# A change to a kernel

A Trainium2 kernel in Tile for eight cores. Each change is traced through the code before it is run; then its result is given, and at the end why.

## The inputs

From the reference program:

~~~python
kernel_name = 'mk_flamingo_gated_d1_seqx_r4_ca9f71'
~~~

The reference program's inputs, by name, type and shape, before any split over the cores:

~~~text
x: bfloat16 [4, 512, 256]
ctx_512: bfloat16 [4, 1601, 128]
g_xattn: bfloat16 [1]
g_ffn: bfloat16 [1]
L0_xattn_Wk: bfloat16 [256, 256]
L0_xattn_bk: bfloat16 [256]
L0_xattn_Wq: bfloat16 [256, 256]
L0_xattn_bq: bfloat16 [256]
L0_xattn_Wv: bfloat16 [256, 256]
L0_xattn_bv: bfloat16 [256]
L0_xattn_Wck: bfloat16 [128, 256]
L0_xattn_bck: bfloat16 [256]
L0_xattn_Wcq: bfloat16 [256, 256]
L0_xattn_bcq: bfloat16 [256]
L0_xattn_Wcv: bfloat16 [128, 256]
L0_xattn_bcv: bfloat16 [256]
L0_xattn_Wp: bfloat16 [256, 256]
L0_xattn_bp: bfloat16 [256]
L0_ffn_sg: bfloat16 [704, 256]
L0_ffn_su: bfloat16 [704, 256]
L0_ffn_sd: bfloat16 [256, 704]
L0_ffn_rg: bfloat16 [7, 704, 256]
L0_ffn_ru: bfloat16 [7, 704, 256]
L0_ffn_rd: bfloat16 [7, 256, 704]
L0_ffn_wr: bfloat16 [7, 256]
L0_ffn_rb: bfloat16 [7]
~~~

## The kernel

This version passes the check below.

~~~python
from concourse import mybir
import concourse.bass as bass
from concourse.masks import make_identity
from concourse.kernels.custom_comms.mesh import tile_mesh_allgather_device
BF = mybir.dt.bfloat16
F32 = mybir.dt.float32
F16 = mybir.dt.float16
U32 = mybir.dt.uint32
I32 = mybir.dt.int32
AF = mybir.ActivationFunctionType
OP = mybir.AluOpType
PSUM = bass.MemoryType.PSUM
T = 512
C = 256
CC = 128
S = 1601
NCH = 13
SP = NCH * 128
NEG = -1.0e30
S_LOW, S_HIGH = 1.0e-25, 1.0e30
I = 704
E = 7
EPS = 1e-5
WIDE = 272
MOFF = [0, 128, 256, 384, 512, 576]
def input_shard_spec():
    b = ("core_a", "core_b")
    return {"x": (b, None, None), "ctx_512": (b, None, None)}
def kernel(tc, ins, outs):
    nc = tc.nc
    v, sc, gp, te, sy = nc.vector, nc.scalar, nc.gpsimd, nc.tensor, nc.sync
    x = ins["x"][0]
    ctx = ins["ctx_512"][0]
    W = {k[9:]: a[:] for k, a in ins.items() if k.startswith("L0_xattn_")}
    Fw = {k[7:]: a[:] for k, a in ins.items() if k.startswith("L0_ffn_")}
    out = outs[0][:]
    par_v = nc.vector.partition_id() % 2
    import contextlib
    with contextlib.ExitStack() as st:
        def pool(name, bufs, space=None):
            kw = {"space": space} if space else {}
            return st.enter_context(tc.tile_pool(name=name, bufs=bufs, **kw))
        cp = pool("const", 1)
        wp = pool("work", 2)
        pp = pool("probs", 4)
        hp = pool("hid", 4)
        psS = pool("psS", 2, PSUM)
        psV = pool("psV", 1, PSUM)
        psG = pool("psG", 2, PSUM)
        psD = pool("psD", 1, PSUM)
        def ct(shape, dt, name):
            return cp.tile(shape, dt, name=name)
        flow = []
        def run(gen):
            for _ in gen:
                pass
        made = {}
        def once(shape, dt, name):
            if name not in made:
                made[name] = ct(shape, dt, name)
            return made[name]
        xp = ct([128, 2, 2, C], BF, "xp")
        sy.dma_start(out=xp[:], in_=x.rearrange("(a p two) c -> p a two c", two=2, p=128))
        ctxT = ct([128, 1, SP], BF, "ctxT")
        sy.dma_start(out=ctxT[:, :, 0:1600], in_=ctx[0:1600, :], transpose=True)
        v.memset(ctxT[:, :, 1600:SP], 0.0)
        sy.dma_start(out=ctxT[:, 0, 1600:1601], in_=ctx[1600:1601, :].rearrange("a c -> c a"))
        xa = ct([128, 4, C], BF, "xa")
        sy.dma_start(out=xa[:], in_=x.rearrange("(a p) c -> p a c", p=128))
        def load_w(eng, name, k):
            t = ct([128, k, C], BF, "w_" + name)
            eng.dma_start(out=t[:], in_=W[name].rearrange("(k p) o -> p k o", p=128))
            return t
        bcol = ct([128, 4, 2], BF, "bcol")
        def load_b(eng, i, n):
            eng.dma_start(out=bcol[:, i, :], in_=W[n].rearrange("(k p) -> p k", p=128))
        Wck = load_w(sc, "Wck", 1)
        Wcq = load_w(sc, "Wcq", 2)
        load_b(sc, 0, "bcq")
        Wcv = load_w(sc, "Wcv", 1)
        Wk = load_w(sy, "Wk", 2)
        Wv = load_w(sy, "Wv", 2)
        Wq = load_w(sy, "Wq", 2)
        Wp = load_w(sy, "Wp", 2)
        brow = ct([128, C], BF, "brow")
        gts = ct([128, 2], BF, "gts")
        rbb = ct([128, E], BF, "rbb")
        wr = ct([128, C], BF, "wr")
        identf = ct([128, 128], F32, "identf")
        ident = ct([128, 128], F16, "ident")
        half = ct([128, 4], F32, "halfc")
        hm = ct([128, 8, 1], F16, "hm")
        hmf = ct([128, 8], F32, "hmf")
        m2 = ct([128, 2, 64], BF, "m2")
        mask = ct([128, 1, 64], BF, "mask")
        Vc = ct([128, NCH, 16, 17], F16, "Vc")
        Vs = ct([128, 4, 16, 17], F16, "Vs")
        pz = ct([128, 8, 128], BF, "pz")
        bcolf = ct([128, 4, 2], F32, "bcolf")
        xo = ct([128, 2, C], BF, "xo")
        ho = ct([128, 2, C], F16, "ho")
        hoT = ct([128, 2, 256], F16, "hoT")
        KcT = ct([128, 2, SP], F16, "KcT")
        Qc = ct([128, 2, 2, 8, 128], F16, "Qc")
        Qs = ct([128, 2, 2, 8, 128], F16, "Qs")
        gT, uT, dT = [], [], []
        for e in range(E + 1):
            g_s = Fw["sg"] if e == 0 else Fw["rg"][e - 1]
            u_s = Fw["su"] if e == 0 else Fw["ru"][e - 1]
            d_s = Fw["sd"] if e == 0 else Fw["rd"][e - 1]
            g = ct([128, 2, I], BF, f"gT{e}")
            u = ct([128, 2, I], BF, f"uT{e}")
            d = ct([128, 5, C], BF, f"dT{e}")
            sy.dma_start(out=g[:], in_=g_s, transpose=True)
            sy.dma_start(out=u[:], in_=u_s, transpose=True)
            sy.dma_start(out=d[:, 0:5, :], in_=d_s[:, 0:640], transpose=True)
            if e == 0:
                dlast = ct([128, E + 1, C], BF, "dlast")
                sy.dma_start(out=dlast[:, 0:1, :], in_=d_s[:, 576:704], transpose=True)
            if e == 1:
                sy.dma_start(out=dlast[:, 1:E + 1, :].rearrange("p e c -> p (e c)").unsqueeze(1),
                             in_=Fw["rd"].rearrange("e c i -> (e c) i")[:, 576:704], transpose=True)
            gT.append(g)
            uT.append(u)
            dT.append(d)
        def rstd_of(var, n):
            r = wp.tile([128, n], F32, name="rstd")
            ve = wp.tile([128, n], F32, name="ve")
            v.tensor_scalar(ve[:], var, EPS, None, OP.add)
            gp.tensor_tensor(r[:], ve[:], half[:, 0:n], OP.pow)
            return r
        def stats(mv, i, src):
            bs = wp.tile([128, 6], F32, name="bs")
            v.bn_stats(bs[:], src)
            v.bn_aggr(mv[:, i, :], bs[:])
        def centre(dst, src, i, mv, r):
            v.tensor_scalar(dst[:, i, :], src[:, i, :], mv[:, i, 0:1], r[:, i:i + 1],
                            OP.subtract, OP.mult)
        def mask_heads(eng, Q, g, a, qb, h0, h1):
            n = h1 - h0
            return eng.tensor_tensor(Q[:, g, a, h0:h1], qb[:, a:a + 1, :].to_broadcast([128, n, 128]),
                              hm[:, h0:h1].to_broadcast([128, n, 128]), OP.mult)
        deferred = []
        def queries(Q, Wx, bi, g):
            ps = psG.tile([128, 512], F32, name="psq", tag="gu")
            for k in range(2):
                te.matmul(ps[:, 0:256], lhsT=Wx[:, k, 128 * g:128 * g + 128], rhs=hoT[:, k, :],
                          start=(k == 0), stop=(k == 1))
            qb = ct([128, 2, 128], F16, f"qb{bi}{g}")
            v.tensor_scalar(qb[:, 0], ps[:, 0:128], bcolf[:, bi, g:g + 1], None, OP.add)
            mask_heads(v, Q, g, 0, qb, 0, 4)
            if Q is Qc and g == 0:
                mask_heads(v, Q, g, 0, qb, 4, 6)
                for h in range(6, 8):
                    sc.activation(Q[:, g, 0, h, :], ps[:, 0:128], AF.Identity, scale=hmf[:, h:h + 1],
                                  bias=bhm[:, h:h + 1])
            else:
                mask_heads(gp, Q, g, 0, qb, 4, 8)
            v.tensor_scalar(qb[:, 1], ps[:, 128:256], bcolf[:, bi, g:g + 1], None, OP.add)
            deferred.append((Q, g, qb))
        def value_pair(j, eng):
            ps = psG.tile([128, 512], F32, name="psv", tag="gu")
            n = min(2, NCH - j)
            for i in range(n):
                te.matmul(ps[:, 256 * i:256 * i + 256], lhsT=ctxT[:, 0, 128 * (j + i):128 * (j + i) + 128],
                          rhs=Wcv[:, 0, :], start=True, stop=True)
            r = 65 if j == 12 else 128
            src = ps[0:r, 0:256 * n].rearrange("p (j h d) -> p (j h) d", j=n, h=16)
            dst = Vc[0:r, j:j + n, :, 0:16].rearrange("p j h d -> p (j h) d")
            if eng is sc:
                sc.copy(dst, src)
            else:
                eng.tensor_copy(dst, src)
        ET = mybir.EngineType
        by_hand = tc.manual_schedule(engines={ET.DVE, ET.PE, ET.Pool, ET.Activation})
        by_hand.__enter__()
        make_identity(nc, identf[:])
        gp.memset(hmf[:], 1.0)
        gp.affine_select(out=hmf[:], in_=hmf[:], compare_op=OP.is_ge, fill=0.0, base=0,
                         pattern=[[-16, 8]], channel_multiplier=1)
        gp.affine_select(out=hmf[:], in_=hmf[:], compare_op=OP.is_ge, fill=0.0, base=15,
                         pattern=[[16, 8]], channel_multiplier=-1)
        v.memset(half[:], -0.5)
        v.memset(m2[:], 1.0)
        gp.affine_select(out=m2[:], in_=m2[:], compare_op=OP.is_ge, fill=0.0, base=0,
                         pattern=[[1, 2], [2, 64]], channel_multiplier=-1)
        v.memset(Vc[:, 0:12, :, 16:17], 1.0)
        v.memset(Vc[:, 12, :, :], 0.0)
        v.memset(Vc[0:65, 12, :, 16:17], 1.0)
        v.memset(Vs[:, :, :, 16:17], 1.0)
        v.tensor_copy(ident[:], identf[:])
        v.tensor_copy(hm[:, :, 0], hmf[:])
        v.memset(pz[:], 0.0)
        gp.memset(wr[:], 0.0)
        for i, n in enumerate(("bq", "bv", "bcv")):
            load_b(gp, 1 + i, n)
        def cross_keys0(j):
            ps = psS.tile([128, 1024], F32, name="psk0", tag="s")
            n = min(1024, SP - j)
            for i in range(0, n, 512):
                w = min(512, n - i)
                te.matmul(ps[:, i:i + w], lhsT=Wck[:, 0, 0:128],
                          rhs=ctxT[:, 0, j + i:j + i + w], start=True, stop=True)
            sc.copy(KcT[:, 0, j:j + n], ps[:, 0:n])
        cross_keys0(0)
        cross_keys0(1024)
        mvo = ct([128, 2, 2], F32, "mvo")
        for i in range(2):
            stats(mvo, i, xp[:, i, bass.ds(par_v, 1), :].rearrange("p o c -> p (o c)"))
        ro = rstd_of(mvo[:, :, 1], 2)
        v.tensor_copy(xo[:].unsqueeze(2), xp[:, :, bass.ds(par_v, 1), :])
        v.tensor_copy(bcolf[:, 0:1], bcol[:, 0:1])
        bhm = ct([128, 8], F32, "bhm")
        v.tensor_scalar(bhm[:], hmf[:], bcolf[:, 0, 0:1], None, OP.mult)
        gp.dma_start(out=brow[:], in_=W["bp"].partition_broadcast(128))
        gp.dma_start(out=gts[:, 0:1], in_=ins["g_xattn"][:].partition_broadcast(128))
        gp.dma_start(out=gts[:, 1:2], in_=ins["g_ffn"][:].partition_broadcast(128))
        gp.dma_start(out=rbb[:], in_=Fw["rb"].partition_broadcast(128))
        gp.dma_start(out=wr[0:E, :], in_=Fw["wr"])
        for i in range(2):
            centre(ho, xo, i, mvo, ro)
        value_pair(0, sc)
        pts = [psD.tile([128, 1024], F16, name="pt0", tag="d"), psV.tile([128, 1024], F16, name="pt1", tag="pv")]
        for i in range(2):
            for k in range(2):
                te.transpose(pts[k][:, 128 * i:128 * i + 128], ho[:, i, 128 * k:128 * k + 128], ident[:])
        mva = ct([128, 4, 2], F32, "mva")
        for k in range(2):
            v.tensor_copy(hoT[:, k, :], pts[k][:, 0:256])
        queries(Qc, Wcq, 0, 0)
        value_pair(2, sc)
        for i in range(4):
            stats(mva, i, xa[:, i, :])
        ra = rstd_of(mva[:, :, 1], 4)
        v.tensor_copy(mask[:], m2[:, bass.ds(par_v, 1), :])
        mk = ct([128, 2, 128], BF, "mk")
        identb = ct([128, 128], BF, "identb")
        ones = ct([128, 128], BF, "ones")
        iota8 = ct([128, 8], F32, "iota8")
        KsT = ct([128, 2, 512], F16, "KsT")
        haT = ct([128, 2, 512], F16, "haT")
        tg = ct([128, 2], F32, "tg")
        tgq = ct([128, 1], F32, "tgq")
        tgh = ct([128, 1], F32, "tgh")
        xb = ct([128, 2, C], F32, "xb")
        wrT = ct([128, 2, 8], F32, "wrT")
        def self_keys(g):
            ps = psG.tile([128, 512], F32, name="psks", tag="gu")
            for k in range(2):
                te.matmul(ps[:], lhsT=Wk[:, k, 128 * g:128 * g + 128], rhs=haT[:, k, :],
                          start=(k == 0), stop=(k == 1))
            v.tensor_copy(KsT[:, g, :], ps[:])
        def keys1(j, eng):
            ps = psG.tile([128, 512], F32, name="psk1", tag="gu")
            w = min(512, SP - j)
            te.matmul(ps[:, 0:w], lhsT=Wck[:, 0, 128:256], rhs=ctxT[:, 0, j:j + w], start=True, stop=True)
            eng.tensor_copy(KcT[:, 1, j:j + w], ps[:, 0:w])
        def setup():
            ha = ct([128, 4, C], F16, "ha")
            value_pair(4, v)
            yield
            for i in range(4):
                centre(ha, xa, i, mva, ra)
            value_pair(6, v)
            yield
            v.tensor_copy(bcolf[:, 1:4], bcol[:, 1:4])
            value_pair(8, v)
            yield
            for k in range(2):
                pt = psG.tile([128, 1024], F16, name="pt", tag="gu")
                for i in range(4):
                    te.transpose(pt[:, 128 * i:128 * i + 128], ha[:, i, 128 * k:128 * k + 128], ident[:])
                v.tensor_copy(haT[:, k, :], pt[:, 0:512])
                yield
            queries(Qs, Wq, 1, 0)
            yield
            self_keys(0)
            yield
            value_pair(10, v)
            yield
            value_pair(12, v)
            yield
            for j in range(4):
                ps = psG.tile([128, 512], F32, name="psvs", tag="gu")
                for k in range(2):
                    te.matmul(ps[:, 0:256], lhsT=haT[:, k, 128 * j:128 * j + 128], rhs=Wv[:, k, :],
                              start=(k == 0), stop=(k == 1))
                v.tensor_copy(Vs[:, j, :, 0:16], ps[:, 0:256].rearrange("p (h d) -> p h d", h=16))
                if j % 2:
                    yield
            keys1(0, v)
            yield
            queries(Qc, Wcq, 0, 1)
            yield
            keys1(512, v)
            yield
            queries(Qs, Wq, 1, 1)
            yield
            keys1(1024, v)
            yield
            keys1(1536, v)
            self_keys(1)
            yield
            for Q, g, qb in deferred:
                mask_heads(gp, Q, g, 1, qb, 0, 8)
            v.memset(ones[:], 1.0)
            v.memset(mk[:, 0, 64:128], 0.0)
            v.memset(mk[:, 1, 0:64], NEG)
            v.tensor_scalar(mk[:, 0, 0:64], mask[:, 0, :], 1.0, -NEG, OP.subtract, OP.mult)
            v.tensor_copy(mk[:, 1, 64:128], mk[:, 0, 0:64])
            v.tensor_copy(identb[:], identf[:])
            gp.iota(iota8[:], pattern=[[1, 8]], base=0, channel_multiplier=0,
                    allow_small_or_imprecise_dtypes=True)
            sc.activation(tg[:], gts[:], AF.Tanh)
            v.tensor_scalar(tgq[:], tg[:, 1:2], 0.25, None, OP.mult)
            v.tensor_scalar(tgh[:], tg[:, 1:2], 0.5, None, OP.mult)
            bvs = ct([128, 2, 1], F16, "bvs")
            v.tensor_tensor(bvs[:], bcolf[:, 2, :].unsqueeze(2), bcolf[:, 3, :].unsqueeze(2), OP.add)
            bvr = ct([128, 2, 128], F16, "bvr")
            v.tensor_copy(bvr[:], bvs[:].to_broadcast([128, 2, 128]))
            wrf = ct([128, C], F32, "wrf")
            v.tensor_copy(wrf[:], wr[:])
            yield
            yield
            psb = psD.tile([128, 512], F32, name="psb", tag="d")
            for k in range(2):
                te.matmul(psb[:, 0:256], lhsT=bvr[:, k, :], rhs=Wp[:, k, :], start=(k == 0), stop=(k == 1))
            bpf = ct([128, C], F32, "bpf")
            v.tensor_tensor(bpf[:], psb[:, 0:256], brow[:], OP.add)
            for a in range(2):
                v.scalar_tensor_tensor(xb[:, a, :], bpf[:], tg[:, 0:1], xo[:, a, :], OP.mult, OP.add)
            v.memset(dlast[0:64], 0.0)
            yield
            pt = psD.tile([128, 512], F32, name="ptw", tag="d")
            for k in range(2):
                te.transpose(pt[:, 128 * k:128 * k + 128], wrf[:, 128 * k:128 * k + 128], identf[:])
            v.tensor_copy(wrT[:], pt[:, 0:256].rearrange("p (k t) -> p k t", k=2)[:, :, 0:8])
        def attention(between, finish):
            todo = []
            for a in range(2):
                for g in range(2):
                    blocks = [(0, j) for j in range(NCH)]
                    blocks[11:11] = [(1, j) for j in range(2 * a + 2)]
                    todo += [(a, g, s, j, i == 0, i == len(blocks) - 1) for i, (s, j) in enumerate(blocks)]
            fifo = []
            pvs = {}
            oks = {}
            yTs = {0: [], 1: []}
            for n in range(len(todo) + 2):
                if n < len(todo):
                    a, g, s, j, _, _ = todo[n]
                    K, Q = (KcT, Qc) if s == 0 else (KsT, Qs)
                    part = s == 1 and j == 2 * a + 1
                    diag = s == 1 and j >= 2 * a
                    ps = psS.tile([128, 1024], F32, name="pss", tag="s")
                    if part:
                        te.matmul(ps[:, 0:512], lhsT=K[:, g, 128 * j:128 * j + 128],
                                  rhs=Q[:, g, a, :, 64:128], start=True, stop=True)
                        P = pz
                        sc.activation(P[:, :, 64:128], ps[:, 0:512].rearrange("p (h q) -> p h q", h=8),
                                      AF.Exp, scale=0.25)
                        v.tensor_tensor(P[:, :, 64:128], P[:, :, 64:128], mask[:].to_broadcast([128, 8, 64]), OP.mult)
                    else:
                        for i in range(2):
                            te.matmul(ps[:, 512 * i:512 * i + 512], lhsT=K[:, g, 128 * j:128 * j + 128],
                                      rhs=Q[:, g, a, 4 * i:4 * i + 4, :], start=True, stop=True)
                        P = pp.tile([128, 8, 128], BF, name="P")
                        sc.activation(P[:], ps[:].rearrange("p (h q) -> p h q", h=8), AF.Exp, scale=0.25)
                        if diag:
                            v.tensor_tensor(P[:, :, 0:64], P[:, :, 0:64], mask[:].to_broadcast([128, 8, 64]), OP.mult)
                    fifo.append(P)
                if n >= 2:
                    a, g, s, j, first, last = todo[n - 2]
                    V = Vc if s == 0 else Vs
                    P = fifo.pop(0)
                    if first:
                        pvs[g] = psV.tile([128, 512], F32, name="pv", tag="pv")
                    pvv = pvs[g][:, 0:272].rearrange("p (s h d) -> p s h d", s=2, h=8)
                    for h in range(8):
                        te.matmul(pvv[:, s, h, :], lhsT=P[:, h, :], rhs=V[:, j, 8 * g + h, :],
                                  start=(first and h == 0), stop=(last and h == 7), skip_group_check=True)
                    if last:
                        rc = wp.tile([128, 2, 8, 1], F32, name="rc")
                        v.reciprocal(rc[:], pvv[:, :, :, 16:17])
                        end = a == 1 and g == 1
                        tr = normalise(a, g, pvv, rc, yTs[a], *((psV, "pv", sc) if end else ()))
                        next(tr)
                        sums = wp.tile([128, 2, 8, 1], F32, name="sums")
                        v.tensor_copy(sums[:], pvv[:, :, :, 16:17])
                        if g == 0:
                            oks[a] = wp.tile([128, 2], F32, name="ok")
                        sm = wp.tile([128, 2, 8, 1], F32, name="sm")
                        v.tensor_scalar(sm[:], sums[:], S_LOW, None, OP.is_gt)
                        v.scalar_tensor_tensor(sm[:], sums[:], S_HIGH, sm[:], OP.is_lt, OP.mult)
                        v.tensor_reduce(oks[a][:, g:g + 1], sm[:].rearrange("p s h o -> p (s h o)"),
                                        mybir.AxisListType.X, OP.min)
                        flow.append(tr)
                        if g == 1:
                            flow.append(finish(a, yTs[a], oks[a]))
                if n < len(todo) + 1:
                    between(n)
        def flag_of(a, ok):
            okb = wp.tile([128, 2], BF, name="okb")
            v.tensor_copy(okb[:], ok[:])
            ps = psG.tile([128, 512], F32, name="psok", tag="gu")
            te.matmul(ps[:, 0:2], lhsT=ones[:], rhs=okb[:], start=True, stop=True)
            bad = ct([128, 2], I32, f"bad{a}")
            v.tensor_scalar(bad[:], ps[:, 0:2], 127.5, None, OP.is_lt)
            v.tensor_tensor(bad[:, 0:1], bad[:, 0:1], bad[:, 1:2], OP.max)
            return bad
        def normalise(a, g, pvv, rc, yT, pool=psD, tag="d", eng=None):
                yt = wp.tile([128, 2, 8, 16], F32, name="yt")
                v.tensor_tensor(yt[:], pvv[:, :, :, 0:16], rc[:].to_broadcast([128, 2, 8, 16]), OP.mult)
                y = wp.tile([128, 8, 16], F16, name="y")
                v.tensor_tensor(y[:], yt[:, 0], yt[:, 1], OP.add)
                yield
                yield
                pt = pool.tile([128, 1024], F16, name="pty", tag=tag)
                te.transpose(pt[:, 0:128], y[:].rearrange("p h d -> p (h d)"), ident[:])
                if len(yT) == g:
                    yT.append(ct([128, 128], F16, f"yT{a}{g}"))
                if eng is sc:
                    sc.copy(yT[g][:], pt[:, 0:128])
                    yield
                else:
                    v.tensor_copy(yT[g][:], pt[:, 0:128])
        def safe_attention(a, yT):
            nself = 128 * (2 * a + 2)
            mb_ = wp.tile([128, 2, 512], F32, name="mb")
            gp.memset(mb_[:], 0.0)
            gp.affine_select(out=mb_[:], in_=mb_[:], compare_op=OP.is_ge, fill=NEG, base=256 * a,
                             pattern=[[1, 2], [-1, 512]], channel_multiplier=2)
            mq = wp.tile([128, 1, 512], F32, name="mq")
            v.tensor_copy(mq[:], mb_[:, bass.ds(par_v, 1), :])
            for g in range(2):
                mx = wp.tile([128, 2, 8, 4], F32, name="mx")
                v.memset(mx[:], 3.0 * NEG)
                for h in range(8):
                    for c, j in enumerate(range(0, 1600, 512)):
                        n = min(512, S - j)
                        ps = psG.tile([128, 512], F32, name="psm", tag="gu")
                        te.matmul(ps[:, 0:n], lhsT=Qc[:, g, a, h, :], rhs=KcT[:, g, j:j + n], start=True, stop=True)
                        v.tensor_reduce(mx[:, 0, h, c:c + 1], ps[:, 0:n], mybir.AxisListType.X, OP.max)
                    ps = psG.tile([128, 512], F32, name="psm", tag="gu")
                    te.matmul(ps[:, 0:nself], lhsT=Qs[:, g, a, h, :], rhs=KsT[:, g, 0:nself], start=True, stop=True)
                    ms = wp.tile([128, 512], F32, name="ms")
                    v.tensor_tensor(ms[:, 0:nself], ps[:, 0:nself], mq[:, 0, 0:nself], OP.add)
                    v.tensor_reduce(mx[:, 1, h, 0:1], ms[:, 0:nself], mybir.AxisListType.X, OP.max)
                m = wp.tile([128, 2, 8], F32, name="m")
                v.tensor_reduce(m[:], mx[:], mybir.AxisListType.X, OP.max)
                md = wp.tile([128, 2, 8, 128], BF, name="md")
                for s in range(2):
                    for h in range(8):
                        v.tensor_scalar(md[:, s, h, :], ident[:], m[:, s, h:h + 1], -1.0, OP.mult, OP.mult)
                pv = psD.tile([128, 512], F32, name="pvs", tag="d")
                pvv = pv[:, 0:272].rearrange("p (s h d) -> p s h d", s=2, h=8)
                blocks = [(0, j) for j in range(NCH)] + [(1, j) for j in range(2 * a + 2)]
                for bi, (s, j) in enumerate(blocks):
                    K, V, Q = (KcT, Vc, Qc) if s == 0 else (KsT, Vs, Qs)
                    diag = s == 1 and j >= 2 * a
                    ps = psS.tile([128, 1024], F32, name="pss", tag="s")
                    for i in range(2):
                        o = ps[:, 512 * i:512 * i + 512]
                        te.matmul(o, lhsT=K[:, g, 128 * j:128 * j + 128], rhs=Q[:, g, a, 4 * i:4 * i + 4, :],
                                  start=True, stop=False)
                        te.matmul(o, lhsT=ones[:], rhs=md[:, s, 4 * i:4 * i + 4, :], start=False, stop=not diag)
                        if diag:
                            d = j - 2 * a
                            te.matmul(o, lhsT=identb[:], rhs=mk[:, d:d + 1, :].to_broadcast([128, 4, 128]),
                                      start=False, stop=True)
                    P = pp.tile([128, 8, 128], BF, name="P")
                    sc.activation(P[:], ps[:].rearrange("p (h q) -> p h q", h=8), AF.Exp, scale=0.25)
                    for h in range(8):
                        te.matmul(pvv[:, s, h, :], lhsT=P[:, h, :], rhs=V[:, j, 8 * g + h, :],
                                  start=(bi == 0 and h == 0), stop=(bi == len(blocks) - 1 and h == 7),
                                  skip_group_check=True)
                rc = wp.tile([128, 2, 8, 1], F32, name="rc")
                v.reciprocal(rc[:], pvv[:, :, :, 16:17])
                run(normalise(a, g, pvv, rc, yT, psG, "gu"))
        res = [ct([128, WIDE], BF, "res0"), ct([128, C], BF, "res1")]
        def post(a, yT, st, pool=psD, tag="d"):
            ps = pool.tile([128, 512], F32, name="psp", tag=tag)
            for k in range(2):
                te.matmul(ps[:, 0:256], lhsT=yT[k][:], rhs=Wp[:, k, :], start=(k == 0), stop=(k == 1))
            acc = once([128, 1, C], F32, f"acc{a}")
            v.scalar_tensor_tensor(acc[:, 0, :], ps[:, 0:256], tg[:, 0:1], xb[:, a, :], OP.mult, OP.add)
            mv = wp.tile([128, 2], F32, name="mv")
            bs = wp.tile([128, 6], F32, name="bs")
            v.bn_stats(bs[:], acc[:, 0, :])
            v.bn_aggr(mv[:], bs[:])
            r = rstd_of(mv[:, 1:2], 1)
            h2 = wp.tile([128, C], F16, name="h2")
            v.tensor_scalar(h2[:], acc[:, 0, :], mv[:, 0:1], r[:], OP.subtract, OP.mult)
            yield
            yield
            yield
            if pool is psV:
                yield
            pt = pool.tile([128, 1024], F16, name="pth", tag=tag)
            for k in range(2):
                te.transpose(pt[:, 128 * k:128 * k + 128], h2[:, 128 * k:128 * k + 128], ident[:])
            h2T = once([128, 2, 128], F16, f"h2T{a}")
            src = pt[:, 0:256].rearrange("p (k t) -> p k t", k=2)
            if pool is psV:
                sc.copy(h2T[:], src)
            else:
                v.tensor_copy(h2T[:], src)
            st.update(acc=acc, h2T=h2T, mv=mv, r=r)
            yield
        def route(a, st, gate, pool=psD, tag="d"):
            acc, mv, r = st["acc"], st["mv"], st["r"]
            h2 = wp.tile([128, C], F32, name="h2f")
            v.tensor_scalar(h2[:], acc[:, 0, :], mv[:, 0:1], r[:], OP.subtract, OP.mult)
            yield
            pt = pool.tile([128, 512], F32, name="ptf", tag=tag)
            for k in range(2):
                te.transpose(pt[:, 128 * k:128 * k + 128], h2[:, 128 * k:128 * k + 128], identf[:])
            h2Tf = wp.tile([128, 2, 128], F32, name="h2Tf")
            v.tensor_copy(h2Tf[:], pt[:, 0:256].rearrange("p (k t) -> p k t", k=2))
            yield
            ps = pool.tile([128, 512], F32, name="psl", tag=tag)
            for k in range(2):
                te.matmul(ps[:, 0:8], lhsT=h2Tf[:, k, :], rhs=wrT[:, k, :], start=(k == 0), stop=(k == 1))
            lg = wp.tile([128, 8], F32, name="lg")
            v.memset(lg[:, 7:8], -3.0e38)
            v.tensor_tensor(lg[:, 0:E], ps[:, 0:E], rbb[:], OP.add)
            top = wp.tile([128, 8], F32, name="top")
            v.max(top[:], lg[:])
            ix = wp.tile([128, 8], U32, name="ix")
            v.max_index(ix[:], top[:], lg[:])
            ixf = wp.tile([128, 2], F32, name="ixf")
            v.tensor_copy(ixf[:], ix[:, 0:2])
            dl = wp.tile([128, 1], F32, name="dl")
            v.tensor_tensor(dl[:], top[:, 0:1], top[:, 1:2], OP.subtract)
            th = wp.tile([128, 1], F32, name="th")
            sc.activation(th[:], dl[:], AF.Tanh, scale=0.5)
            yield
            w2 = wp.tile([128, 2], F32, name="w2")
            v.tensor_scalar(w2[:, 0:1], th[:], 1.0, gate[:], OP.add, OP.mult)
            v.tensor_scalar(w2[:, 1:2], th[:], -1.0, gate[:], OP.mult, OP.mult)
            v.tensor_tensor(w2[:, 1:2], w2[:, 1:2], gate[:], OP.add)
            o1 = wp.tile([128, 8], F32, name="o1")
            v.tensor_scalar(o1[:], iota8[:], ixf[:, 0:1], w2[:, 0:1], OP.is_equal, OP.mult)
            o2 = wp.tile([128, 8], F32, name="o2")
            v.tensor_scalar(o2[:], iota8[:], ixf[:, 1:2], w2[:, 1:2], OP.is_equal, OP.mult)
            we = once([128, 8], F32, f"we{a}")
            st.update(we=we, routed=v.tensor_tensor(we[:], o1[:], o2[:], OP.add).ins)
            yield
        exps_left = [True]
        def ffn_early(a, acc, h2T, we, routed):
            def down(e, hb):
                dn = psD.tile([128, 512], F32, name="dn", tag="d")
                for m in range(6):
                    te.matmul(dn[:, 0:256], lhsT=hb[:, m, :], rhs=dT[e][:, m, :] if m < 5 else dlast[:, e, :],
                              start=(m == 0), stop=(m == 5))
                w = tgh[:] if e == 0 else we[:, e - 1:e]
                dst = res[a][:, 0:C] if e == E else acc[:, 0, :]
                v.scalar_tensor_tensor(dst, dn[:, 0:256], w, acc[:, 0, :], OP.mult, OP.add)
            prev = None
            for e in range(E + 1):
                hb = hp.tile([128, 6, 128], BF, name="hb")
                for m in range(0, 6, 2):
                    gu = psG.tile([128, 2, 2, 128], F32, name="gu", tag="gu")
                    for q, wt in enumerate((gT[e], uT[e])):
                        for r in range(2):
                            o = MOFF[m + r]
                            for k in range(2):
                                te.matmul(gu[:, q, r, :], lhsT=wt[:, k, o:o + 128], rhs=h2T[:, k, :],
                                          start=(k == 0), stop=(k == 1))
                    t = hp.tile([128, 2, 128], BF, name="t")
                    if exps_left[0]:
                        sc.activation(t[:], gu[:, 0], AF.Tanh, scale=0.5)
                        p = hp.tile([128, 2, 128], BF, name="p")
                        v.scalar_tensor_tensor(p[:], t[:], 1.0, gu[:, 0], OP.add, OP.mult)
                        v.tensor_tensor(hb[:, m:m + 2, :], p[:], gu[:, 1], OP.mult)
                    else:
                        sc.activation(t[:], gu[:, 0], AF.Silu)
                        v.scalar_tensor_tensor(hb[:, m:m + 2, :], t[:], 2.0, gu[:, 1], OP.mult, OP.mult)
                    yield
                    if m == 2 and prev:
                        down(*prev)
                        yield
                prev = (e, hb)
            down(*prev)
            yield
        def ffn_late(a, st):
            acc, h2T = st["acc"], st["h2T"]
            def down(e, hb):
                dn = psD.tile([128, 512], F32, name="dnb", tag="d")
                for m in range(6):
                    te.matmul(dn[:, 0:256], lhsT=hb[:, m, :], rhs=dT[e][:, m, :] if m < 5 else dlast[:, e, :],
                              start=(m == 0), stop=(m == 5))
                    if m == 2:
                        yield
                w = tg[:, 1:2] if e == 0 else st["we"][:, e - 1:e]
                dst = res[a][:, 0:C] if e == E else acc[:, 0, :]
                v.scalar_tensor_tensor(dst, dn[:, 0:256], w, acc[:, 0, :], OP.mult, OP.add)
                yield
            prev = iter(())
            for e in range(E + 1):
                hb = hp.tile([128, 6, 128], BF, name="hb")
                for m in range(0, 6, 3):
                    gu = psS.tile([128, 2, 4, 128], F32, name="gub", tag="s")
                    for q, wt in enumerate((gT[e], uT[e])):
                        for r in range(3):
                            o = MOFF[m + r]
                            for k in range(2):
                                te.matmul(gu[:, q, r, :], lhsT=wt[:, k, o:o + 128], rhs=h2T[:, k, :],
                                          start=(k == 0), stop=(k == 1))
                    t = hp.tile([128, 3, 128], BF, name="tb")
                    sc.activation(t[:], gu[:, 0, 0:3], AF.Silu)
                    v.tensor_tensor(hb[:, m:m + 3, :], t[:], gu[:, 1, 0:3], OP.mult)
                    next(prev, None)
                    yield
                prev = down(e, hb)
            for _ in prev:
                pass
        ov = out.rearrange("b (a p two) c -> a p b (two c)", two=2, p=128)
        def share(a, name):
            every = ct([128, 8, WIDE if a == 0 else C], BF, f"every{a}{name}")
            tile_mesh_allgather_device(tc, every[:], res[a][:], "R p f -> S p R f",
                                       replica_groups=[list(range(8))])
            if a == 0:
                o4 = out.rearrange("b (a p two) c -> a p b two c", two=2, p=128)[0]
                for b in range(4):
                    (sy if b % 2 else sc).dma_start(out=o4[:, b], in_=every[:, 2 * b:2 * b + 2, 0:C])
            else:
                ev = every[:].rearrange("p (b two) c -> p b (two c)", two=2)
                sy.dma_start(out=ov[a, :, 0:2], in_=ev[:, 0:2])
                sc.dma_start(out=ov[a, :, 2:4], in_=ev[:, 2:4])
            return every
        pieces = setup()
        state = {}
        def finish(a, yT, ok):
            st = state[a] = {"y": yT}
            where = (psV, "pv") if a else (psD, "d")
            if a == 0:
                run(pieces)
            yield from post(a, yT, st, *where)
            if a == 1:
                state["late"] = ffn_late(1, st)
            yield from route(a, st, tgh if a else tgq, *where)
            st["bad"] = flag_of(a, ok)
            if a == 0:
                v.tensor_copy(res[0][:, C:WIDE], st["bad"][:, 0:1].to_broadcast([128, WIDE - C]))
                state["early"] = ffn_early(0, st["acc"], st["h2T"], st["we"], st["routed"])
        def between(n):
            if flow:
                if next(flow[0], None) is None and not flow[0].gi_frame:
                    flow.pop(0)
            if 0 not in state:
                next(pieces, None)
            elif "early" in state and n % 8:
                next(state["early"], None)
        attention(between, finish)
        exps_left[0] = False
        early = state["early"]
        for gen in flow:
            for _ in gen:
                if next(early, 0) is not None and "late" in state:
                    next(state["late"], None)
        run(early)
        by_hand.__exit__(None, None, None)
        badA, yA = state[0]["bad"], state[0]["y"]
        badB, yB = state[1]["bad"], state[1]["y"]
        again = share(0, "first")
        with tc.manual_schedule(engines={ET.DVE, ET.PE, ET.Activation}):
            run(state["late"])
        bad = ct([128, 2], I32, "bad")
        v.tensor_tensor(bad[:, 0:1], badA[:, 0:1], badB[:, 0:1], OP.max)
        anyA = ct([128, 1], F32, "anyA")
        v.tensor_reduce(anyA[:], again[:, :, C:C + 1].rearrange("p r o -> p (r o)"), mybir.AxisListType.X, OP.max)
        v.tensor_copy(bad[:, 1:2], anyA[:])
        flags = [nc.values_load(bad[0:1, i:i + 1], min_val=0, max_val=1,
                                skip_runtime_bounds_check_because="a comparison's 0 or 1") for i in range(2)]
        with tc.If(flags[0] > 0):
            for a, y in ((0, yA), (1, yB)):
                safe_attention(a, y)
                st = {}
                run(post(a, y, st))
                run(route(a, st, tgh))
                run(ffn_late(a, st))
        with tc.If(flags[1] > 0):
            share(0, "again")
        share(1, "first")
~~~

## The check

Each version is built for the chip and then run in the instruction-level simulator with its race detector on. The run must end, and the outputs must be finite and agree with the reference within bounds. A version can fail by a data race, a semaphore race, a deadlock, NaN or inf, wrong values, a read of memory that it has not written, or a refusal by the build. The simulator fills memory that was never written with NaN and refuses most reads of bytes that still belong to an earlier tile. Tile gives a tile its slot at its first write; tiles of one tag take their slots in the order in which the code first writes them, while other ready work may be reordered; a deadlock over slots is found when the kernel is built.

## Change 1, to the kernel above

~~~diff
--- before.py
+++ after.py
@@ -257,49 +257,59 @@
             eng.tensor_copy(KcT[:, 1, j:j + w], ps[:, 0:w])
         def setup():
             ha = ct([128, 4, C], F16, "ha")
-            value_pair(4, v)
-            yield
-            for i in range(4):
-                centre(ha, xa, i, mva, ra)
-            value_pair(6, v)
-            yield
-            v.tensor_copy(bcolf[:, 1:4], bcol[:, 1:4])
-            value_pair(8, v)
-            yield
-            for k in range(2):
+            def self_values(j):
+                ps = psG.tile([128, 512], F32, name="psvs", tag="gu")
+                for i in range(2):
+                    for k in range(2):
+                        te.matmul(ps[:, 256 * i:256 * i + 256], lhsT=haT[:, k, 128 * (j + i):128 * (j + i) + 128],
+                                  rhs=Wv[:, k, :], start=(k == 0), stop=(k == 1))
+                v.tensor_copy(Vs[:, j:j + 2, :, 0:16].rearrange("p j h d -> p (j h) d"),
+                              ps[:].rearrange("p (j h d) -> p (j h) d", j=2, h=16))
+            def transposed(k):
                 pt = psG.tile([128, 1024], F16, name="pt", tag="gu")
                 for i in range(4):
                     te.transpose(pt[:, 128 * i:128 * i + 128], ha[:, i, 128 * k:128 * k + 128], ident[:])
                 v.tensor_copy(haT[:, k, :], pt[:, 0:512])
-                yield
+            yield
+            yield
+            value_pair(4, v)
+            yield
+            keys1(0, v)
+            yield
+            for i in range(4):
+                centre(ha, xa, i, mva, ra)
+            value_pair(6, v)
+            v.tensor_copy(bcolf[:, 1:4], bcol[:, 1:4])
+            yield
             queries(Qs, Wq, 1, 0)
             yield
+            transposed(0)
+            yield
+            value_pair(8, v)
+            yield
+            transposed(1)
+            yield
+            value_pair(10, v)
+            yield
             self_keys(0)
             yield
-            value_pair(10, v)
+            queries(Qc, Wcq, 0, 1)
             yield
             value_pair(12, v)
             yield
-            for j in range(4):
-                ps = psG.tile([128, 512], F32, name="psvs", tag="gu")
-                for k in range(2):
-                    te.matmul(ps[:, 0:256], lhsT=haT[:, k, 128 * j:128 * j + 128], rhs=Wv[:, k, :],
-                              start=(k == 0), stop=(k == 1))
-                v.tensor_copy(Vs[:, j, :, 0:16], ps[:, 0:256].rearrange("p (h d) -> p h d", h=16))
-                if j % 2:
-                    yield
-            keys1(0, v)
-            yield
-            queries(Qc, Wcq, 0, 1)
+            self_values(0)
+            yield
+            queries(Qs, Wq, 1, 1)
             yield
             keys1(512, v)
             yield
-            queries(Qs, Wq, 1, 1)
-            yield
             keys1(1024, v)
             yield
+            self_values(2)
+            yield
+            self_keys(1)
+            yield
             keys1(1536, v)
-            self_keys(1)
             yield
             for Q, g, qb in deferred:
                 mask_heads(gp, Q, g, 1, qb, 0, 8)
@@ -335,12 +345,22 @@
             for k in range(2):
                 te.transpose(pt[:, 128 * k:128 * k + 128], wrf[:, 128 * k:128 * k + 128], identf[:])
             v.tensor_copy(wrT[:], pt[:, 0:256].rearrange("p (k t) -> p k t", k=2)[:, :, 0:8])
+        pending = []
+        def settle(keep=0):
+            while len(pending) > keep:
+                pending.pop(0)()
+        def gap(n=1):
+            for _ in range(n):
+                if pending:
+                    pending.pop(0)()
+        last_check = []
         def attention(between, finish):
             todo = []
             for a in range(2):
                 for g in range(2):
                     blocks = [(0, j) for j in range(NCH)]
-                    blocks[11:11] = [(1, j) for j in range(2 * a + 2)]
+                    at = 11 if a or g else 13
+                    blocks[at:at] = [(1, j) for j in range(2 * a + 2)]
                     todo += [(a, g, s, j, i == 0, i == len(blocks) - 1) for i, (s, j) in enumerate(blocks)]
             fifo = []
             pvs = {}
@@ -369,6 +389,9 @@
                         if diag:
                             v.tensor_tensor(P[:, :, 0:64], P[:, :, 0:64], mask[:].to_broadcast([128, 8, 64]), OP.mult)
                     fifo.append(P)
+                if n == len(todo) + 1:
+                    between(n)
+                    settle()
                 if n >= 2:
                     a, g, s, j, first, last = todo[n - 2]
                     V = Vc if s == 0 else Vs
@@ -389,11 +412,16 @@
                         v.tensor_copy(sums[:], pvv[:, :, :, 16:17])
                         if g == 0:
                             oks[a] = wp.tile([128, 2], F32, name="ok")
-                        sm = wp.tile([128, 2, 8, 1], F32, name="sm")
-                        v.tensor_scalar(sm[:], sums[:], S_LOW, None, OP.is_gt)
-                        v.scalar_tensor_tensor(sm[:], sums[:], S_HIGH, sm[:], OP.is_lt, OP.mult)
-                        v.tensor_reduce(oks[a][:, g:g + 1], sm[:].rearrange("p s h o -> p (s h o)"),
-                                        mybir.AxisListType.X, OP.min)
+                        def check(a=a, g=g, sums=sums):
+                            sm = wp.tile([128, 2, 8, 1], F32, name="sm")
+                            v.tensor_scalar(sm[:], sums[:], S_LOW, None, OP.is_gt)
+                            v.scalar_tensor_tensor(sm[:], sums[:], S_HIGH, sm[:], OP.is_lt, OP.mult)
+                            v.tensor_reduce(oks[a][:, g:g + 1], sm[:].rearrange("p s h o -> p (s h o)"),
+                                            mybir.AxisListType.X, OP.min)
+                        if end:
+                            last_check.append(check)
+                        else:
+                            check()
                         flow.append(tr)
                         if g == 1:
                             flow.append(finish(a, yTs[a], oks[a]))
@@ -413,8 +441,8 @@
                 v.tensor_tensor(yt[:], pvv[:, :, :, 0:16], rc[:].to_broadcast([128, 2, 8, 16]), OP.mult)
                 y = wp.tile([128, 8, 16], F16, name="y")
                 v.tensor_tensor(y[:], yt[:, 0], yt[:, 1], OP.add)
-                yield
-                yield
+                for _ in range(2 if eng is sc else 5 if g == 0 else 3):
+                    yield
                 pt = pool.tile([128, 1024], F16, name="pty", tag=tag)
                 te.transpose(pt[:, 0:128], y[:].rearrange("p h d -> p (h d)"), ident[:])
                 if len(yT) == g:
@@ -484,17 +512,22 @@
                 te.matmul(ps[:, 0:256], lhsT=yT[k][:], rhs=Wp[:, k, :], start=(k == 0), stop=(k == 1))
             acc = once([128, 1, C], F32, f"acc{a}")
             v.scalar_tensor_tensor(acc[:, 0, :], ps[:, 0:256], tg[:, 0:1], xb[:, a, :], OP.mult, OP.add)
+            gap()
             mv = wp.tile([128, 2], F32, name="mv")
             bs = wp.tile([128, 6], F32, name="bs")
             v.bn_stats(bs[:], acc[:, 0, :])
+            yield
             v.bn_aggr(mv[:], bs[:])
             r = rstd_of(mv[:, 1:2], 1)
+            gap()
+            yield
+            gap()
             h2 = wp.tile([128, C], F16, name="h2")
             v.tensor_scalar(h2[:], acc[:, 0, :], mv[:, 0:1], r[:], OP.subtract, OP.mult)
             yield
-            yield
-            yield
             if pool is psV:
+                gap()
+                yield
                 yield
             pt = pool.tile([128, 1024], F16, name="pth", tag=tag)
             for k in range(2):
@@ -511,29 +544,33 @@
             acc, mv, r = st["acc"], st["mv"], st["r"]
             h2 = wp.tile([128, C], F32, name="h2f")
             v.tensor_scalar(h2[:], acc[:, 0, :], mv[:, 0:1], r[:], OP.subtract, OP.mult)
+            gap()
             yield
             pt = pool.tile([128, 512], F32, name="ptf", tag=tag)
             for k in range(2):
                 te.transpose(pt[:, 128 * k:128 * k + 128], h2[:, 128 * k:128 * k + 128], identf[:])
             h2Tf = wp.tile([128, 2, 128], F32, name="h2Tf")
             v.tensor_copy(h2Tf[:], pt[:, 0:256].rearrange("p (k t) -> p k t", k=2))
+            gap()
             yield
             ps = pool.tile([128, 512], F32, name="psl", tag=tag)
             for k in range(2):
                 te.matmul(ps[:, 0:8], lhsT=h2Tf[:, k, :], rhs=wrT[:, k, :], start=(k == 0), stop=(k == 1))
             lg = wp.tile([128, 8], F32, name="lg")
             v.memset(lg[:, 7:8], -3.0e38)
+            gap()
             v.tensor_tensor(lg[:, 0:E], ps[:, 0:E], rbb[:], OP.add)
             top = wp.tile([128, 8], F32, name="top")
             v.max(top[:], lg[:])
             ix = wp.tile([128, 8], U32, name="ix")
             v.max_index(ix[:], top[:], lg[:])
-            ixf = wp.tile([128, 2], F32, name="ixf")
-            v.tensor_copy(ixf[:], ix[:, 0:2])
             dl = wp.tile([128, 1], F32, name="dl")
             v.tensor_tensor(dl[:], top[:, 0:1], top[:, 1:2], OP.subtract)
             th = wp.tile([128, 1], F32, name="th")
             sc.activation(th[:], dl[:], AF.Tanh, scale=0.5)
+            ixf = wp.tile([128, 2], F32, name="ixf")
+            v.tensor_copy(ixf[:], ix[:, 0:2])
+            gap()
             yield
             w2 = wp.tile([128, 2], F32, name="w2")
             v.tensor_scalar(w2[:, 0:1], th[:], 1.0, gate[:], OP.add, OP.mult)
@@ -555,12 +592,22 @@
                               start=(m == 0), stop=(m == 5))
                 w = tgh[:] if e == 0 else we[:, e - 1:e]
                 dst = res[a][:, 0:C] if e == E else acc[:, 0, :]
-                v.scalar_tensor_tensor(dst, dn[:, 0:256], w, acc[:, 0, :], OP.mult, OP.add)
+                def add():
+                    v.scalar_tensor_tensor(dst, dn[:, 0:256], w, acc[:, 0, :], OP.mult, OP.add)
+                if exps_left[0]:
+                    add()
+                else:
+                    pending.append(add)
             prev = None
             for e in range(E + 1):
                 hb = hp.tile([128, 6, 128], BF, name="hb")
                 for m in range(0, 6, 2):
-                    gu = psG.tile([128, 2, 2, 128], F32, name="gu", tag="gu")
+                    settle(2)
+                    if exps_left[0] or m != 2:
+                        gu = psG.tile([128, 512], F32, name="gu", tag="gu")
+                    else:
+                        gu = psS.tile([128, 1024], F32, name="gus", tag="s")
+                    gu = gu[:, 0:512].rearrange("p (q r t) -> p q r t", q=2, r=2)
                     for q, wt in enumerate((gT[e], uT[e])):
                         for r in range(2):
                             o = MOFF[m + r]
@@ -575,31 +622,39 @@
                         v.tensor_tensor(hb[:, m:m + 2, :], p[:], gu[:, 1], OP.mult)
                     else:
                         sc.activation(t[:], gu[:, 0], AF.Silu)
-                        v.scalar_tensor_tensor(hb[:, m:m + 2, :], t[:], 2.0, gu[:, 1], OP.mult, OP.mult)
+                        def up(hb=hb, m=m, t=t, gu=gu):
+                            v.scalar_tensor_tensor(hb[:, m:m + 2, :], t[:], 2.0, gu[:, 1], OP.mult, OP.mult)
+                        pending.append(up)
                     yield
                     if m == 2 and prev:
+                        settle(2)
                         down(*prev)
                         yield
                 prev = (e, hb)
+            settle()
             down(*prev)
             yield
         def ffn_late(a, st):
             acc, h2T = st["acc"], st["h2T"]
             def down(e, hb):
+                settle(1)
                 dn = psD.tile([128, 512], F32, name="dnb", tag="d")
                 for m in range(6):
                     te.matmul(dn[:, 0:256], lhsT=hb[:, m, :], rhs=dT[e][:, m, :] if m < 5 else dlast[:, e, :],
                               start=(m == 0), stop=(m == 5))
                     if m == 2:
                         yield
-                w = tg[:, 1:2] if e == 0 else st["we"][:, e - 1:e]
-                dst = res[a][:, 0:C] if e == E else acc[:, 0, :]
-                v.scalar_tensor_tensor(dst, dn[:, 0:256], w, acc[:, 0, :], OP.mult, OP.add)
+                def add():
+                    w = tg[:, 1:2] if e == 0 else st["we"][:, e - 1:e]
+                    dst = res[a][:, 0:C] if e == E else acc[:, 0, :]
+                    v.scalar_tensor_tensor(dst, dn[:, 0:256], w, acc[:, 0, :], OP.mult, OP.add)
+                pending.append(add)
                 yield
             prev = iter(())
             for e in range(E + 1):
                 hb = hp.tile([128, 6, 128], BF, name="hb")
                 for m in range(0, 6, 3):
+                    settle(1)
                     gu = psS.tile([128, 2, 4, 128], F32, name="gub", tag="s")
                     for q, wt in enumerate((gT[e], uT[e])):
                         for r in range(3):
@@ -609,12 +664,16 @@
                                           start=(k == 0), stop=(k == 1))
                     t = hp.tile([128, 3, 128], BF, name="tb")
                     sc.activation(t[:], gu[:, 0, 0:3], AF.Silu)
-                    v.tensor_tensor(hb[:, m:m + 3, :], t[:], gu[:, 1, 0:3], OP.mult)
+                    def up(hb=hb, m=m, t=t, gu=gu):
+                        v.tensor_tensor(hb[:, m:m + 3, :], t[:], gu[:, 1, 0:3], OP.mult)
+                    pending.append(up)
                     next(prev, None)
                     yield
                 prev = down(e, hb)
+            settle()
             for _ in prev:
                 pass
+            settle()
         ov = out.rearrange("b (a p two) c -> a p b (two c)", two=2, p=128)
         def share(a, name):
             every = ct([128, 8, WIDE if a == 0 else C], BF, f"every{a}{name}")
@@ -640,6 +699,8 @@
             if a == 1:
                 state["late"] = ffn_late(1, st)
             yield from route(a, st, tgh if a else tgq, *where)
+            for check in last_check:
+                check()
             st["bad"] = flag_of(a, ok)
             if a == 0:
                 v.tensor_copy(res[0][:, C:WIDE], st["bad"][:, 0:1].to_broadcast([128, WIDE - C]))
~~~

### Trace

1. Hunks in order.
- `setup()`: reorders the set-up pieces, adds `self_values(j)` (one psG tile, two `Vs` blocks) and `transposed(k)`, and opens with two empty yields.
- `pending`, `settle`, `gap`, `last_check`: host-side lists of deferred DVE emissions.
- `attention`: for (a,g)=(0,0) the self blocks go to position 13; at `n == len(todo) + 1` it calls `between(n)` and `settle()` before the PV matmuls; the last `check` is deferred.
- `normalise`: 2, 5 or 3 yields.
- `post`, `route`: yields moved, `gap()` calls added, `ixf` moved after `th`.
- `ffn_early`: `up` and `add` deferred once `exps_left[0]` is False; m == 2 uses psS tag "s".
- `ffn_late`: `up` and `add` deferred, with `settle(1)`.
- `finish`: runs `last_check` before `flag_of`.

2. Set-up order. Piece k runs in `between(k)`. `value_pair(4)` runs at n=2 and PV block 4 at n=6. Pair 6 runs at 4 (needed at 8), pair 8 at 7 (10), pair 10 at 9 (12), pair 12 at 12 (14). Self scores for (0,0) come at n=13; `queries(Qs, Wq, 1, 0)` ran at 5 and `self_keys(0)` at 10. `self_values(0)` runs at 13 and is read at 15. (0,1) starts at n=15: `keys1(0)` ran at 3, `queries(Qc, Wcq, 0, 1)` at 11, `keys1(512)` at 15 (needed 19), `keys1(1024)` at 16 (23), `self_keys(1)` at 18 (26), `keys1(1536)` at 19 (29). `self_values(2)` runs at 17. The a=1 masks run at 20, ahead of n=30. Every producer precedes its reader.

3. `self_values` layout: `Vs[:, j:j + 2, :, 0:16]` merges j (step 272) with h (step 17, count 16); 16·17 = 272, so the merge is exact. Its two matmul groups share one 2 KiB bank but run one after the other, and the Trainium skill says that `first_mm` clears bits and not data, so the finished first half keeps its values.

4. When does `ffn_early` start? `todo` holds 15+15+17+17 = 64 entries, so n runs 0..65. (0,1) ends at n=31. Its `normalise` has 3 yields, one spent by `next(tr)`; n=31 and 32 take the others and n=33 ends and pops it. `finish(0)` starts at n=34. `post` on psD yields 4 times (after `bn_stats`, after `rstd_of`, after `h2`, at the end) and `route` 4 times, so n=34..41 take 8 yields and n=42 sets `state["early"]`. The same `between(42)` takes the first early step.

5. How far does it get during attention? n=42..65 is 24 calls, the new `between(65)` included; `n % 8` drops 48, 56 and 64. That leaves 21 steps. Total yields of `ffn_early`: 3 for e=0, 4 each for e=1..7, and one final, 32. Steps 20 and 21 are (5,0) and (5,2). Eleven yields remain. All of those 21 ran with `exps_left[0]` True, so `pending` is empty.

6. Flow after attention: `normalise(1,1)` with `eng is sc` has 2+1 yields, one spent, so 2 iterations. `finish(1)` on psV: `post` yields 6 (three, then two in `if pool is psV`, then the end), `route` 4. Total 12 iterations. `normalise(1,0)`, added at n=48, was popped at n=52.

7. Is there a slot cycle from deferral? Run `pending` (U = up, A = add):
- it 1: step 22, `down(4)`: [A4]. it 2: step 23: [A4, U54].
- it 3: `gap()` emits A4; step 24: [U54, U60]. it 4: gap emits U54; step 25, psS: [U60, U62].
- it 5: gap emits U60; `down(5)`: [U62, A5]. it 6: gap emits U62; step 27: [A5, U64].
- it 7: no gap; step 28: [A5, U64, U70]. Its psG slot comes from tile (6,0), whose U60 is out.
- it 8: `settle(2)` emits A5; step 29: [U64, U70, U72].
- it 9: gap emits U64; `down(6)`: [U70, U72, A6]; hb6 is complete and A5 has released psD.
- it 10: gap emits U70; step 31: [U72, A6, U74].
- it 11: two gaps in the `route` part emit U72 and A6; step 32: `settle()` emits U74, then `down(*prev)` pushes A7: [A7].

Each reused slot's reader is emitted before the new write, so no cycle appears here. `flag_of(1)` takes a psG slot afterwards, when every U on psG is emitted.

8. Iteration 12: `route` emits `w2` through `we`, with no `gap()` in that part. `next(early, 0)` meets the end of the generator and returns 0, so `next(state["late"], None)` runs once: `settle(1)` on [A7] keeps it (`len(pending) > keep` is 1 > 1, false), one `gub` tile is written and its `up` pushed: [A7, U00]. The loop calls `finish(1)` once more: `check()` and `flag_of`, neither of which pops `pending`.

9. Does anything flush A7 before `res[0]` is used? A7 is `v.scalar_tensor_tensor(dst, ...)` with `dst = res[a][:, 0:C] if e == E`, the sole writer of `res[0][:, 0:C]` on this path. `run(early)` acts on an exhausted generator. `ffn_early` has `settle()` before its last `down`, and none after. Next come `by_hand.__exit__` and `again = share(0, "first")`, which all-gathers `res[a][:]`. Only `run(state["late"])` afterwards reaches the m=3 `settle(1)` that emits A7.

10. Consequence: when `share(0, "first")` is traced, `res[0]` has only columns C:WIDE written, by `v.tensor_copy(res[0][:, C:WIDE], ...)`. Columns 0:256 have never been written. Dependencies follow trace order, so A7 becomes a write after that read and is held behind it. The gather reads 256 unwritten bf16 columns on all partitions, on every core. `share(0, "again")` sits under `tc.If(flags[1] > 0)` and would not repair the first copy in the ordinary case.

11. Remaining places. In `ffn_late`, `settle(1)` before each `gub` leaves at most the newest entry, so the tile two back has been read; `down` settles to 1 before reading hb, so the last `up` of that hb is out; the tail has `settle()` on both sides, so `res[1]` is written before `share(1, "first")`. The deferred `check` reads `sums`, an SBUF copy, and runs before `flag_of(1)`. `ixf` is still written before `o1`.

12. Weighing: the set-up order and the slots hold. The one fault is certain and independent of the schedule: the last `add` of `ffn_early` is still in `pending` when `share(0, "first")` reads `res[0]`. The forecast is a read of never-written memory; a bare NaN report is the nearest alternative label.

Verdict before the run: it reads memory that it has not written, or goes out of bounds (chance of passing: 4 in 100).

### Result

The version read memory that it had not written, or went out of bounds.

~~~text
concourse.bass_interp.WorkerFailure: Worker process crashed during simulation: 8 (exit code 1)
Worker 8 raised RuntimeError: Attempt to read data for sbuf tensor res0_324 (id: 88) accessed memory that's partially uninitialized
~~~

## Trying a fix

Steps 9 and 10 found it: `res0_324` (id 88) is `res0`, partially uninitialized because the last `add` waits in `pending`, and worker 8 stopped on reading it. The repair must empty `pending` before `share(0, "first")`; after `run(early)`, inside the manual schedule, the delay survives.

~~~diff
--- before.py
+++ after.py
@@ -722,4 +722,5 @@
                     next(state["late"], None)
         run(early)
+        settle()
         by_hand.__exit__(None, None, None)
         badA, yA = state[0]["bad"], state[0]["y"]
~~~

The call emits A7 and then U00, so columns 0:256 of `res0` are written before the gather is traced. Both read PSUM tiles whose matmuls are already emitted, and `flag_of(1)` needs neither, so no slot cycle arises. `ffn_late` then resumes with an empty list, which its `settle(1)` calls accept, and its tail already empties the list. What remains is a wrong value or race in the reordered set-up that the first stop hid. Chance of passing: 90 in 100.

The patched version passed the check.

The run confirms that emitting the held closures before the gather is enough for this check; the patched version was not run on a chip. It cures the fault and gives up only the deferral of the first `ffn_late` `up` past this point. That the repair "must empty `pending`", as written before the run, is too strong: the last `add` is the older of two entries, so `settle(1)` there would write `res[0]` in time. No other printed place needs mending.

## Why change 1 failed

The deciding rule is the code's own: a closure in `pending` is no instruction until popped, and it takes its place in program order there. Before the change, `down` in `ffn_early` called `v.scalar_tensor_tensor` directly, so running the generator to its end with `run(early)` sufficed.

On a chip (not run) the gather would send whatever bytes `res0` held, and the a=0 half of the rows in `out` would be wrong, so this is more than a checker's objection.

The trace in hindsight. The forecast was right. Step 9 decided it, on the counts of steps 4 to 8. Recounted: 64 `todo` entries; `early` set at n=42; 24 calls less 48, 56 and 64 give 21 steps; 32 yields leave 11; the flow loop has 2 + 10 = 12 iterations; `pending` ends as the last `add` plus one `up` of `ffn_late`. The patched version, with one `settle()` added, bears out for this check what steps 2, 7 and 11 hold on set-up order, slots and the deferred `check`. No run showed a second fault.

To carry over. When emissions are deferred into a list drained elsewhere, follow the list's contents past the producing generator's last append and up to the first consumer of the result. Exhausting the generator does not empty the list, and a drain that keeps some entries may keep the one that matters.
